# A change to a kernel

A Trainium2 kernel in raw Bass. Each change is traced through the code before it is run; then its result is given, and at the end why.

## The inputs

From the reference program:

~~~python
kernel_name = 'mk_gnn_resnorm_d4_gnn_r32_1c2ccd'
~~~

The reference program's inputs, by name, type and shape:

~~~text
x: float32 [50000, 64]
src: int32 [50000]
dst: int32 [50000]
edge_type_8: int32 [50000]
edge_weight1: float32 [50000, 1]
L1_gnn_W: float32 [8, 64, 64]
L2_gnn_eW1: float32 [129, 128]
L2_gnn_eb1: float32 [128]
L2_gnn_eW2: float32 [128, 128]
L2_gnn_eb2: float32 [128]
L2_gnn_nW1: float32 [192, 128]
L2_gnn_nb1: float32 [128]
L2_gnn_nW2: float32 [128, 64]
L2_gnn_nb2: float32 [64]
L3_gnn_W1: float32 [64, 64]
L3_gnn_b1: float32 [64]
L3_gnn_W2: float32 [64, 64]
L3_gnn_b2: float32 [64]
L3_gnn_W_emb: float32 [64, 64]
L3_gnn_b_emb: float32 [64]
~~~

## The kernel

This version passes the check below. Parts that the changes do not touch are left out, as marked.

~~~python
import itertools
import numpy as np
import concourse.bass as bass
from concourse import mybir
from contextlib import ExitStack
F32 = mybir.dt.float32
F16 = mybir.dt.float16
BF16 = mybir.dt.bfloat16
I32 = mybir.dt.int32
U16 = mybir.dt.uint16
ALU = mybir.AluOpType
ACT = mybir.ActivationFunctionType
AX = mybir.AxisListType
P = 128
N = 50000
D = 64
HID = 128
REL = 8
QUAD = 4
QUADS = 98
ROUNDS = QUADS // 2
QE = QUAD * P
FULLQ = N // QE
RESTQ = N - FULLQ * QE
T = QUADS * QUAD
NR = P * T
PADKEY = NR - 1
CH = 28
CHUNKS = T // CH
CROUNDS = CHUNKS // 2
CW = CH * D
# ... lines 32 to 40 left out
BL = 8
BH = 49
BANKS = 49
RING = 4
SLOTS = 8
UNIT = 28
# ... lines 47 to 50 left out
HELD = 128
# ... lines 52 to 55 left out
XR = 8
# ... lines 57 to 62 left out
WHELD = 64
# ... lines 64 to 74 left out
def rounds(eng, count, body, alone=1):
# ... lines 76 to 82 left out
def prepare(nc, K, src, dst, rel, ew, x, xp):
    with ExitStack() as ctx:
        def sb(name, shape, dt=F32):
            return ctx.enter_context(nc.sbuf_tensor(f"pre_{name}", shape, dt))
        sems = []
        def sem(name):
            sems.append(ctx.enter_context(nc.semaphore(f"pre_{name}")))
            return sems[-1]
        lists = (("src", src, PADKEY), ("dst", dst, PADKEY), ("rel", rel, 0), ("ew", ew, 0))
        raw = [sb(f"raw_{n}", [QUADS, QE], F32 if n == "ew" else I32) for n, _, _ in lists]
# ... lines 93 to 143 left out
        def _(dve):
# ... lines 145 to 157 left out
            nc.vector.tensor_copy(K["iota16"][:, :], iotai[:, 0:T])
# ... lines 159 to 168 left out
            for n, name in enumerate(("src", "dst", "rel", "ew")):
# ... lines 170 to 172 left out
                if n < 2:
                    high, low = K["high_" + name], K["low_" + name]
# ... lines 175 to 178 left out
                    nc.vector.tensor_copy(high[:, :, :], highi[:, :, :]).then_inc(s_v, 1)
# ... lines 180 to 209 left out
def flat(ap):
    return ap[:, :, :].rearrange("p j q -> p (j q)")
class Sorter:
    def __init__(self, nc, K, label, order, name, payload, listing):
        self.nc, self.K, self.label, self.order = nc, K, label, order
        self.listing, self.payload = listing, payload
        self.low, self.high = flat(K["low_" + name]), flat(K["high_" + name])
        self.s = {}
    def sem(self, name):
        if name not in self.s:
            self.s[name] = self.K["semaphore"](f"order_{name}")
        return self.s[name]
# ... lines 222 to 234 left out
        self.prior = sb("prior", [BH, T, BL], I32)
# ... lines 236 to 252 left out
        self.within = sb("within", [1, STEPS], I32)
# ... lines 254 to 256 left out
        self.p_k, self.p_ht, self.p_v = p_k, p_ht, p_v
        self.place = sb("place", [P, T, 4], I32)
        self.target = sb("target", [P, T], I32)
        self.rank = sb("rank", [P, T])
# ... lines 261 to 268 left out
    def step(self, dve, op):
        self.n += 1
        op.then_inc(self.sem("pre"), 1)
        dve.wait_ge(self.sem("pre"), self.n)
    def dve_digits(self, dve):
# ... lines 274 to 276 left out
        nc.vector.tensor_copy(self.low16[:, :], self.low).then_inc(self.sem("pre"), 1)
# ... lines 278 to 305 left out
    def counted(self, c, copy):
        return copy(self.counts[:, c * PARTT:(c + 1) * PARTT, :],
                    self.p_h[c % len(self.p_h)][0:BH, 0:PARTT * BL].rearrange("p (t l) -> p t l", l=BL))
    def act_counts(self, act, c):
        act.wait_ge(self.sem("ph"), c + 1)
        self.counted(c, self.nc.scalar.copy).then_inc(self.sem("counts"), 1)
    def dve_counts(self, dve, c):
        dve.wait_ge(self.sem("ph"), c + 1)
        self.counted(c, self.nc.vector.tensor_copy).then_inc(self.sem("counts"), 1)
    def dve_prefix(self, dve):
        nc, K = self.nc, self.K
# ... lines 317 to 322 left out
        self.nc.tensor.matmul(self.p_s[0:BH, 0:1], self.K["after"][0:BH, 0:BH], self.row[:, :],
                              start=True, stop=True).then_inc(self.sem("base"), 1)
    def dve_starts(self, dve):
        nc, K = self.nc, self.K
# ... lines 327 to 331 left out
        nc.vector.tensor_copy(self.prior[:, 0, :], self.starts[:, :]).then_inc(self.sem("pre"), 1)
# ... lines 333 to 338 left out
    def dve_split(self, dve):
# ... lines 340 to 343 left out
        nc.vector.tensor_copy(prior16[:, :, 1, :], self.upper).then_inc(self.sem("prior"), 1)
    def dve_passed(self, dve):
        nc, K = self.nc, self.K
        self.step(dve, nc.vector.tensor_scalar(self.endi[:, :], self.ends[:, :], -1.0, 0.0, ALU.add, ALU.max))
        self.step(dve, nc.vector.tensor_scalar(self.tilei[:, :], self.endi[:, :], 7, None, ALU.logical_shift_right))
        self.step(dve, nc.vector.tensor_tensor(self.lastb[:, :], self.tilei[:, :], K["bucket"][0:BH, :], ALU.add))
        self.step(dve, nc.vector.tensor_copy(self.endi[:, :], self.lastb[:, :]))
        nc.vector.tensor_scalar(self.groupi[:, 0:1], self.endi[:, BL - 1:BL], 4, None, ALU.logical_shift_right
                                ).then_inc(self.sem("pre"), 1)
        self.n += 1
        self.step(dve, nc.vector.tensor_scalar(self.groupi[:, 1:3], self.endi[:, BL // 2 - 1:BL:BL // 2], 3, None,
                                               ALU.logical_shift_right))
        nc.vector.tensor_scalar(self.group[:, :], self.groupi[:, :], 1.0, None, ALU.add).then_inc(self.sem("group"), 1)
        for l in range(BL):
            op = nc.vector.tensor_scalar(self.begun[:, l, :], K["batch"][0:BH, :], self.ends[:, l:l + 1], None,
                                         ALU.is_ge)
        op.then_inc(self.sem("group"), 1)
        for l in range(BL):
            nc.vector.tensor_scalar(self.passed[:, l, :], K["iota"][0:BH, :], self.lastb[:, l:l + 1], None,
                                    ALU.is_gt).then_inc(self.sem("passed"), 1)
    def pe_steps(self, pe):
        nc, K = self.nc, self.K
# ... lines 366 to 379 left out
    def dve_table(self, dve):
        nc, K, order = self.nc, self.K, self.order
# ... lines 382 to 394 left out
            self.step(dve, nc.vector.tensor_copy(order["keys"][:, part], self.p_j[half][:, 0:T]))
# ... lines 396 to 403 left out
        if "halves" in order:
# ... lines 405 to 412 left out
            halves = order["halves"][0:1, :, :]
            half_i = self.steps_i[:, :].rearrange("p (g k) -> p g k", k=HS)
            half_c = self.clipped[:, :].rearrange("p (g k) -> p g k", k=HS)
            nc.vector.tensor_scalar(halves[:, :, 0:1], half_i[:, :, HS - 1:HS], 1.0, None, ALU.add)
            self.step(dve, nc.vector.tensor_scalar(self.clipped[:, :], self.clipped[:, :], 2, None,
                                                   ALU.logical_shift_right))
            nc.vector.tensor_scalar(halves[:, :, 1:2], half_c[:, :, HS - 1:HS], 1.0, None, ALU.add
# ... lines 420 to 422 left out
        self.step(dve, nc.vector.tensor_scalar(self.clipped[:, :], self.clipped[:, :], 1 if "halves" in order else 3,
# ... lines 424 to 429 left out
        self.step(dve, nc.vector.tensor_copy(order["table"][:, :], self.steps_i[:, :]))
        self.step(dve, nc.vector.tensor_scalar(order["table"][:, :], order["table"][:, :], HELD - 1, None,
                                               ALU.bitwise_and))
        self.step(dve, nc.vector.tensor_scalar(order["table"][:, :], order["table"][:, :], 6, None,
                                               ALU.logical_shift_left))
        self.step(dve, nc.vector.tensor_scalar(self.within[:, :], self.within[:, :], 22 if "halves" in order else 23, None,
                                               ALU.logical_shift_left))
        nc.vector.tensor_tensor(order["table"][:, :], self.within[:, :], order["table"][:, :], ALU.bitwise_or
                                ).then_inc(self.sem("steps"), 1)
    def dve_payload(self, dve):
        nc, K, place = self.nc, self.K, self.place
        other, third, extra = self.payload
        nc.vector.tensor_copy(place[:, :, 0], flat(K[other])).then_inc(self.sem("place"), 1)
        nc.vector.scalar_tensor_tensor(out=place[:, :, 1], in0=self.low, scalar=float(P), in1=self.high,
                                       op0=ALU.mult, op1=ALU.add).then_inc(self.sem("place"), 1)
        if third == "rel":
            nc.vector.scalar_tensor_tensor(out=place[:, :, 2], in0=flat(K["src"]), scalar=float(REL),
                                           in1=flat(K["rel"]), op0=ALU.mult, op1=ALU.add
                                           ).then_inc(self.sem("place"), 1)
        else:
            nc.vector.tensor_copy(place[:, :, 2], flat(K[third])).then_inc(self.sem("place"), 1)
        if extra is None:
            nc.vector.memset(place[:, :, 3], 0).then_inc(self.sem("place"), 1)
        else:
            nc.vector.tensor_copy(place.bitcast(F32)[:, :, 3], flat(K[extra])).then_inc(self.sem("place"), 1)
    def dve_rank(self, dve, q):
# ... lines 456 to 458 left out
        if q >= 2:
            dve.wait_ge(self.sem("rank"), q - 1)
# ... lines 461 to 466 left out
        op.then_inc(self.sem("rank"), 1)
    def dve_unit(self, dve, u):
# ... lines 469 to 472 left out
        dve.wait_ge(self.sem("rank"), UQ * (u + 1))
# ... lines 474 to 480 left out
        nc.vector.scalar_tensor_tensor(out=self.pos[:, :], in0=self.first[:, :, 0], scalar=256.0,
                                       in1=self.rank[:, part], op0=ALU.mult, op1=ALU.add).then_inc(s_pos, 1)
# ... lines 483 to 493 left out
    def pe_spread(self, pe, q):
        n = len(self.p_k)
        if q >= n:
            pe.wait_ge(self.sem("rank"), q - n + 1)
# ... lines 498 to 508 left out
    def pe_lookup(self, pe, q):
# ... lines 510 to 512 left out
        if u >= len(self.p_v) and q % UQ == 0:
            pe.wait_ge(self.sem("pos"), 8 * (u - len(self.p_v)) + 1)
        for j in range(QUAD):
            t = q * QUAD + j
            at = (t % UNIT) * 2 * BL
# ... lines 518 to 537 left out
def order_sources(nc, K, sort, x, y):
    with ExitStack() as ctx:
        def sb(name, shape, dt=F32):
            return ctx.enter_context(nc.sbuf_tensor(f"s_{name}", shape, dt))
        def ps(name, shape):
            return ctx.enter_context(nc.psum_tensor(f"s_{name}", shape, F32))
        def sem(name):
            return sort.sem(name)
# ... lines 546 to 549 left out
        hot_high = [sb(f"hot_high{h}", [P, QUAD, P], F16) for h in range(2)]
        hot_low = [sb(f"hot_low{h}", [P, QUAD, T], F16) for h in range(2)]
        NX = 4
        LAG = 2
        xc = [sb(f"xc{h}", [P, HC, D]) for h in range(NX)]
# ... lines 555 to 567 stand in the diff
        rows = sb("rows", [9, HID])
        which = sb("which", [9, 3])
        s_bias = sem("bias")
        s_weights = K["semaphore"]("weights")
        s_xp = K["semaphore"]("x_padded")
        sort.p_steps = p_v[0]
        s_hot = sem("hot")
        s_deg = sem("deg")
        s_root = sem("root")
        s_max = sem("max")
        s_degree = sem("degree")
        s_y = sem("y")
        s_xin = [sem(f"xin{h}") for h in range(NX)]
        s_xout = [sem(f"xout{h}") for h in range(NX)]
        s_put = K["slots_dma"]
# ... lines 583 to 589 stand in the diff
        @block.gpsimd
        def _(pool):
            for t in range(T):
# ... lines 593 to 596 left out
        def _(sp):
            sp.wait_ge(s_xp, 16 * (XPARTS + 1))
            for c in range(HCHUNKS + LAG):
                if c < HCHUNKS:
# ... lines 601 to 609 left out
            for h in range(NX):
                sp.wait_ge(s_xout[h], 16 * (HCHUNKS // NX))
        @block.vector
        def _(dve):
# ... lines 614 to 616 left out
            sort.dve_prefix(dve)
            sort.dve_starts(dve)
            sort.dve_split(dve)
# ... lines 620 to 656 stand in the diff
                    if c == 0:
                        dve.wait_ge(s_degree, 3)
                    dve.wait_ge(s_xin[h], 16 * (c // NX + 1))
                    nc.vector.tensor_tensor(xc[h][:, :, :], xc[h][:, :, :],
# ... lines 661 to 670 stand in the diff
            summed, other = K["summed"]
            nc.vector.tensor_tensor(summed[:, :], summed[:, :], other[:, :], ALU.add)
            nc.vector.memset(K["ones3"][:, :], 1.0)
            b = 0
            def step(op):
                nonlocal b
                op.then_inc(s_bias, 1)
                b += 1
                dve.wait_ge(s_bias, b)
# ... lines 680 to 697 left out
            for b3 in range(3):
# ... lines 699 to 701 left out
                if b3 == 0:
                    step(nc.vector.tensor_scalar(rows[:, :], row16[:, :], which[:, 0:1], None, ALU.mult))
                else:
                    step(nc.vector.scalar_tensor_tensor(out=rows[:, :], in0=row16[:, :], scalar=which[:, b3:b3 + 1],
                                                        in1=rows[:, :], op0=ALU.mult, op1=ALU.add))
            step(nc.vector.tensor_copy(to[:, :], rows[:, :]))
        @block.tensor
        def _(pe):
            for c in range(PARTS):
                sort.pe_counts(pe, c)
            sort.pe_base(pe)
# ... lines 713 to 747 stand in the diff
        def ps(name, shape):
            return ctx.enter_context(nc.psum_tensor(f"{label}_{name}", shape, F32))
        sems = []
        def sem(name):
            sems.append(ctx.enter_context(nc.semaphore(f"stair_{name}")))
            return sems[-1]
        msgs = sb("msgs", [P, HELD * D])
        hot = [sb(f"hot{h}", [P, GS, P]) for h in range(2)]
        stage = [sb(f"stage{r}", [P, 512]) for r in range(RING)] if rows is None else None
        blank = sb("blank", [P, 512])
        if wide:
            ring = ps("ring", [P, 2 * RING * 512])
            nodes = K["iota"]
            spare = [ring[:, n * 512:(n + 1) * 512] for n in range(5, 8)]
            s_half = sem("half")
        else:
            ring = ps("ring", [P, RING * 512])
            nodes = ps("nodes", [P, 512])
            spare = [ps(f"spare{n}", [P, 512]) for n in range(3)]
        step = 2 * D if wide else D
        s_land = K["slots_dma"]
        before = K["landed"]()
# ... lines 770 to 779 left out
        if fresh is not None:
# ... lines 781 to 804 left out
            s_keys = sem("keys")
        if rows is not None:
            s_begun = sem("begun")
            if start is not None:
                s_rows = [sem(f"rows{c}") for c in range(ROWPARTS)]
# ... lines 810 to 815 left out
        if turned is not None:
            keyt = sb("keyt", [KS, 7, P], F16)
# ... lines 818 to 827 left out
        if sort is not None:
            sort.digits(sb)
# ... lines 830 to 835 stand in the diff
            y_to = y_out.rearrange("(p t) f -> p (t f)", p=P) if y_out is not None else None
            flat_x = [[msgs[:, (h * len(weights) + n) * 512:(h * len(weights) + n + 1) * 512]
                       for n in range(len(weights))] for h in range(2)]
            p_x = spare[1:1 + len(weights)] if finish is not None else [spare[1]]
            p_x2 = [p_x, [ring[:, 1024:1536], ring[:, 1536:2048]]] if finish is not None else [[spare[1]], [spare[2]]]
            p_o = [ring[:, h * 512:(h + 1) * 512] for h in range(2)]
            s_pflip = sem("pflip")
            s_flat = sem("flat")
# ... lines 844 to 847 left out
        if finish is not None:
            x_in, full = finish
# ... lines 850 to 868 left out
        def bank(m, count=1):
# ... lines 870 to 902 left out
        def _(pool):
            if fresh is not None:
                pool.wait_ge(s_index, 1)
            for i in range(T):
                if i >= HELD and i % SLOTS == 0:
                    pool.wait_ge(s_room, (i - HELD) // SLOTS + 1)
# ... lines 909 to 929 left out
        def _(sp):
            if fresh is not None:
                sp.dma_start(entry[:, :, :].rearrange("p t c -> p (t c)"),
                             fresh.rearrange("(p t) c -> p (t c)", p=P)).then_inc(s_list, 16)
# ... lines 934 to 956 left out
            if conv is not None:
                ends = list(itertools.accumulate(STORED))
                stores = 0
                def store(m, count):
                    sp.wait_ge(s_y, m + count)
                    if finish is None:
                        sp.dma_start(y_to[:, m * 512:(m + count) * 512], bank(m, count)).then_inc(s_yout, 16)
# ... lines 964 to 966 left out
                    sp.dma_start(to_full[0:112, part], bank(m, count)[0:112, :]).then_inc(s_yout, 16)
                    sp.dma_start(to_full[112:LASTP, part], bank(m, count)[112:LASTP, :]).then_inc(s_yout, 16)
                    last = min((m + count) * BL, LASTT) - m * BL
                    if last > 0:
                        sp.dma_start(full[LASTP * T + m * BL:LASTP * T + m * BL + last, :].rearrange(
                            "(a t) f -> a (t f)", a=1), bank(m, count)[LASTP:P, 0:last * D]).then_inc(s_yout, 16)
# ... lines 973 to 983 left out
            if normed is not None:
                for c in range(CHUNKS + 1):
                    if c < CHUNKS:
                        sp.wait_ge(s_norm, c + 1)
                        sp.dma_start(x_out[:, c * CW:(c + 1) * CW], rows[:, c * CW:(c + 1) * CW]).then_inc(s_xout, 16)
# ... lines 989 to 996 left out
        def _(dve):
# ... lines 998 to 1002 left out
            if fresh is not None:
# ... lines 1004 to 1006 left out
                for c in range(QUAD):
                    nc.vector.tensor_scalar(chosen[:, c, :], tiles_of[:, :], K["slots"][0:PART, c:c + 1], None,
                                            ALU.is_equal).then_inc(s_chosen, 1)
# ... lines 1010 to 1014 left out
                for half in range(2):
                    dve.wait_ge(s_pkeys, half + 1)
                    part = slice(half * T, (half + 1) * T)
                    nc.vector.scalar_tensor_tensor(out=order["keys"][:, part], in0=order["keys"][:, part],
                                                   scalar=float(-P), in1=spare[1 + half][:, 0:T],
# ... lines 1020 to 1022 left out
            for g in range(GROUPS):
                if g >= 2:
                    dve.wait_ge(s_group, g - 1)
                nc.vector.tensor_tensor(hot[g % 2][:, :, :], bc(nodes[:, 0:P].unsqueeze(1), [P, GS, P]),
                                        bc(order["keys"][:, g * GS:(g + 1) * GS].unsqueeze(2), [P, GS, P]),
                                        ALU.is_equal).then_inc(s_hot, 1)
                tiles = dve.value_load(order["gates"][0:1, g, 0:1], min_val=1, max_val=T)
                banks = dve.value_load(order["gates"][0:1, g, 1:2], min_val=1, max_val=BANKS)
                dve.wait_ge(s_ready, tiles)
# ... lines 1032 to 1037 stand in the diff
                        nc.vector.tensor_copy(extra16[:, :, a, :], extrat[:, :, :]).then_inc(s_parts, 1)
                        dve.wait_ge(s_parts, 2 * a + 1)
                        if a < 2:
# ... lines 1041 to 1043 left out
                if turned is not None and g == 2:
                    for half, (a, b) in enumerate(((0, 4), (4, 7))):
                        dve.wait_ge(s_pkeyt, half + 1)
                        nc.vector.tensor_copy(keyt[:, a:b, :], spare[1 + half][0:KS, 0:(b - a) * P].rearrange(
                            "p (k e) -> p k e", e=P)).then_inc(s_keyt, 1)
                if sort is not None:
# ... lines 1050 to 1060 left out
                        sort.dve_split(dve)
                    if g == 32:
                        dve.wait_ge(sort.sem("prior"), 1)
# ... lines 1064 to 1069 stand in the diff
                    nc.vector.tensor_reduce(var[m % 2][:, :], of_nodes(sq[m % 2]), AX.X, ALU.add).then_inc(s_var, 1)
                def inverse_of(m):
                    dve.wait_ge(s_std, m + 1)
                    nc.vector.reciprocal(rstd[m % NC][:, :], std[m % 2][:, :]).then_inc(s_rstd, 1)
                for m in range(BANKS):
# ... lines 1075 to 1079 left out
                    if finish is None:
                        nc.vector.scalar_tensor_tensor(out=of_nodes(bank(m)), in0=of_nodes(bank(m)), scalar=0.0,
                                                       in1=bc(K["dinv"][:, m * BL:(m + 1) * BL].unsqueeze(2), [P, BL, D]),
# ... lines 1083 to 1102 left out
            if normed is not None:
                dve.wait_ge(s_group, GROUPS)
                def spread_of(c):
# ... lines 1106 to 1108 left out
                    nc.vector.reciprocal(rstd[c % 2][:, :], std[:, :]).then_inc(s_rstd, 1)
# ... lines 1110 to 1125 left out
        def _(pe):
# ... lines 1127 to 1144 left out
            if wide:
                if fresh is not None:
# ... lines 1147 to 1154 left out
            if extra is not None:
                pe.wait_ge(s_list, 16)
                for c in range(QUAD):
                    mm = flip128(nc, spare[0][0:PART, c * P:(c + 1) * P],
                                 entry.bitcast(F32)[:, c * PART:(c + 1) * PART, 3], K["ident"][:, :])
                mm.then_inc(s_pextra, 1)
            for g in range(GROUPS):
                _, at = nc.values_load_multi_w_load_instructions(
                    order["table"][0:1, g * GS:(g + 1) * GS], [mybir.EngineType.PE], min_val=0,
                    max_val=((RING * BL - 1) * step << 16) + (HELD - 1) * D,
                    skip_runtime_bounds_check_because="both parts are masked to their rings before they are stored")
                pe.wait_ge(s_go, g + 1)
                for k in range(GS):
                    tile = nc.s_assert_within(
                        at[k] & 0xffff, 0, (HELD - 1) * D,
                        skip_runtime_bounds_check_because="the tile is masked to the ring before it is stored")
                    bucket = nc.s_assert_within(
                        at[k] >> 16, 0, (RING * BL - 1) * step,
                        skip_runtime_bounds_check_because="the bucket is masked to the ring before it is stored")
                    moved = msgs[:, bass.ds(tile, D)]
                    if wide:
                        moved = bc(moved.unsqueeze(1), [P, 2, D])
# ... lines 1177 to 1182 stand in the diff
                            mm = flip128(nc, spare[1 + half][0:KS, (k - a) * P:(k - a + 1) * P],
                                         order["keys"][:, k * KS:(k + 1) * KS], K["ident"][:, :])
                        mm.then_inc(s_pkeyt, 1)
# ... lines 1186 to 1192 left out
            if conv is not None:
                def flips(m):
                    pe.wait_ge(s_stage, BL * (m + 1))
                    if finish is not None:
# ... lines 1197 to 1199 left out
                    of = (bank(m),) if finish is None else (bank(m), x_held[m % XB][:, :])
# ... lines 1201 to 1221 left out
            if normed is not None:
                if wide:
                    pe.wait_ge(s_stage, BL * BANKS)
                for c in range(CHUNKS):
                    pe.wait_ge(s_norm, c + 1)
                    for n in range(NQ):
# ... lines 1228 to 1230 left out
                        for j in range(2):
                            at = (c * CH + n * QUAD + 2 * j) * D
# ... lines 1233 to 1236 left out
        def _(act):
# ... lines 1238 to 1245 left out
            halves = [0]
            def kept(r, h):
                return ring[:, (2 * r + h) * 512:(2 * r + h + 1) * 512].rearrange("p (t f) -> p t f", f=2 * D)[:, :, 0:D]
            def refill(r, of, s_done):
# ... lines 1250 to 1253 left out
                act.wait_ge(s_half, halves[0])
# ... lines 1255 to 1269 left out
            def bank_out(m):
# ... lines 1271 to 1283 left out
                for k in range(BL):
                    at = (r * BL + k) * step
                    nc.scalar.activation(held[:, k * D:(k + 1) * D], ring[:, at:at + D], ACT.Identity,
                                         scale=scale[:, m * BL + k:m * BL + k + 1]).then_inc(s_stage, 1)
# ... lines 1288 to 1310 left out
            for m in range(BANKS):
# ... lines 1312 to 1318 left out
                if wide and not begins:
# ... lines 1320 to 1324 left out
                if rows is not None:
# ... lines 1326 to 1329 left out
                    load_first(m + 2 * RING)
            if rows is None:
                for r in range(RING):
# ... lines 1333 to 1338 stand in the diff
                    if m == 0:
                        act.wait_ge(s_group, GROUPS)
# ... lines 1341 to 1350 left out
                def root_of(m):
# ... lines 1352 to 1354 left out
                    nc.scalar.activation(std[m % 2][:, :], var[m % 2][:, :], ACT.Sqrt, scale=1.0 / D,
# ... lines 1356 to 1367 left out
            if normed is not None:
# ... lines 1369 to 1376 left out
                def turned_out(c):
                    for n in range(NQ):
# ... lines 1379 to 1382 left out
                        nc.scalar.copy(flat_t[c % 2][:, n * QUAD * D:(n + 1) * QUAD * D],
                                       spare[1 + k % 2][:, 0:QUAD * D]).then_inc(s_turn, 1)
# ... lines 1385 to 1394 left out
def mlp_pass(nc, K, order, region, source, expanded, keyrows, ews, messages, sums, weights):
    with ExitStack() as ctx:
        def sb(name, shape, dt=F32):
            return ctx.enter_context(nc.sbuf_tensor(f"m_{name}", shape, dt))
        def ps(name, shape):
            return ctx.enter_context(nc.psum_tensor(f"m_{name}", shape, F32))
        sems = []
        def sem(name):
            sems.append(ctx.enter_context(nc.semaphore(f"mlp_{name}")))
            return sems[-1]
# ... lines 1405 to 1413 left out
        e1 = [piece(2), piece(3)]
        biased = [piece(4), piece(5)]
        e2 = [piece(6), piece(7)]
        ew = [region.bitcast(BF16)[0:9, 2 * (later + n * QE):2 * (later + n * QE) + QE] for n in range(8, 12)]
# ... lines 1418 to 1426 left out
        before = K["landed"]()
# ... lines 1428 to 1430 left out
        s_ew = [sem(f"ew{r}") for r in range(4)]
# ... lines 1432 to 1437 left out
        s_step = sem("step")
# ... lines 1439 to 1443 left out
        s_e1 = sem("e1")
# ... lines 1445 to 1542 left out
        def _(dve):
            nc.vector.memset(blank[:, :], 0.0).then_inc(s_blank, 1)
            nc.vector.tensor_copy(nodes[:, 0:P], K["iota"][:, 0:P]).then_inc(s_nodes, 1)
            def turned(g):
# ... lines 1547 to 1549 left out
                nc.vector.tensor_scalar(hot[g % HOTS][:, :, :].rearrange("p k e -> p (k e)"), keyrow[g % HOTS][:, :],
                                        K["slots"][:, 0:1], None, ALU.is_equal).then_inc(s_turned, 1)
# ... lines 1552 to 1570 left out
            def one_hots(g):
                if g >= HOTS:
                    dve.wait_ge(s_half, 2 * (g - HOTS) + 2)
                nc.vector.tensor_tensor(hot[g % HOTS][:, :, :], bc(nodes[:, 0:P].unsqueeze(1), [P, GS, P]),
                                        bc(order["keys"][:, g * GS:(g + 1) * GS].unsqueeze(2), [P, GS, P]),
                                        ALU.is_equal).then_inc(s_hot, 1)
# ... lines 1577 to 1581 left out
                    tiles = dve.value_load(order["halves"][0:1, e, 0:1], min_val=1, max_val=T)
# ... lines 1583 to 1589 left out
        def _(pe):
# ... lines 1591 to 1593 left out
            for g in range(GROUPS):
                _, at = nc.values_load_multi_w_load_instructions(
                    order["expand"][0:1, g * GS:(g + 1) * GS], [mybir.EngineType.PE], min_val=0,
                    max_val=((T - 1) * D << 16) + (RING * BL - 1) * D,
# ... lines 1598 to 1610 left out
            def turn(q):
# ... lines 1612 to 1614 left out
                at = q % (2 * XR) * QUAD * P
# ... lines 1616 to 1642 left out
            for g in range(GROUPS):
                _, at = nc.values_load_multi_w_load_instructions(
                    table[:, g * GS:(g + 1) * GS], [mybir.EngineType.PE], min_val=0,
                    max_val=((RING * QUAD - 1) * HID << 16) + (WHELD - 1) * HID,
# ... lines 1647 to 1663 left out
        def _(act):
# ... lines 1665 to 1682 left out
            def first(q):
# ... lines 1684 to 1686 left out
                nc.scalar.activation(e1[q % 2], p_1[:, :], ACT.Silu, bias=weights["b1"][:, 0:1]).then_inc(s_e1, 1)
# ... lines 1688 to 1717 left out
def place_and_relate(nc, K, sort, x, agg, x1, xw, wall):
    with ExitStack() as ctx:
        def sb(name, shape, dt=F32):
            return ctx.enter_context(nc.sbuf_tensor(f"d_{name}", shape, dt))
        def ps(name, shape):
            return ctx.enter_context(nc.psum_tensor(f"d_{name}", shape, F32))
        sems = []
        def sem(name):
            sems.append(ctx.enter_context(nc.semaphore(f"relate_{name}")))
            return sems[-1]
# ... lines 1728 to 1742 left out
        p_k = [ps("p_k", [P, QUAD, P])]
        p_ht = [ps("p_ht", [P, QUAD, P])]
        p_v = [ps("p_v", [P, 512])]
# ... lines 1746 to 1768 left out
        before = K["landed"]()
# ... lines 1770 to 1820 left out
        def _(dve):
# ... lines 1822 to 1826 left out
            def norm(c, n):
# ... lines 1828 to 1853 left out
                if n == 6:
                    dve.wait_ge(s_std, c + 1)
                    nc.vector.reciprocal(rstd[:, :], std[:, :]).then_inc(s_w, 1)
# ... lines 1857 to 1955 left out
def node_pass(nc, label, K, kind, ins, outs, weights=None, copy=None, turned=None):
    dense = kind in ("mlp", "conv1", "conv2")
    conv = kind in ("conv1", "conv2")
    normed = kind != "conv1"
    NQ = CH // QUAD
    NS = 2 * NQ
    with ExitStack() as ctx:
        def sb(name, shape, dt=F32):
            return ctx.enter_context(nc.sbuf_tensor(f"{label}_{name}", shape, dt))
        def ps(name, shape):
            return ctx.enter_context(nc.psum_tensor(f"{label}_{name}", shape, F32))
        sems = []
        def sem(name):
            sems.append(ctx.enter_context(nc.semaphore(f"node_{name}")))
            return sems[-1]
# ... lines 1971 to 1996 left out
        if turned is not None:
# ... lines 1998 to 2001 left out
            flat = [sb(f"flat{h}", [P, CW]) for h in range(2)]
# ... lines 2003 to 2027 left out
        def _(sp):
# ... lines 2029 to 2049 left out
            def store_turned(c, h):
                sp.wait_ge(s_t, (c + 1) * NQ)
                sp.dma_start(chunk_of(turned, c), flat[h][:, :]).then_inc(s_tout[h], 16)
# ... lines 2053 to 2092 left out
        def _(dve):
# ... lines 2094 to 2108 left out
            def scale(c, h):
                dve.wait_ge(s_std, c + 1)
                nc.vector.reciprocal(rstd[h][:, :], std[:, :]).then_inc(s_rstd if kind == "norm" else s_w, 1)
# ... lines 2112 to 2117 left out
            def scaled(c, h):
                dve.wait_ge(s_x3, c + 1)
                nc.vector.tensor_tensor(result[1][h][:, :, :], result[0][h][:, :, :],
                                        scale_of("dinv", c), ALU.mult).then_inc(s_done, 1)
# ... lines 2122 to 2131 left out
            def finish(c, h, n, written):
# ... lines 2133 to 2144 left out
            def body(i, first, last):
# ... lines 2146 to 2154 left out
                for h in range(2):
                    c = i * 2 + h
                    if not normed:
# ... lines 2158 to 2160 left out
                        nc.vector.tensor_tensor(result[0][h][:, :, :], value[h][:, :, :],
                                                scale_of("dinv", c), ALU.mult).then_inc(s_done, 1)
# ... lines 2163 to 2211 left out
        def _(act):
# ... lines 2213 to 2217 left out
            def root(c):
# ... lines 2219 to 2239 left out
            def out_of(i, k, first):
                m, c, h, b, n = place(i, k)
                act.wait_ge(s_q, m + 1)
                if n == 0 and not (first and k < NS):
                    act.wait_ge(s_c if normed else s_done, c - 1)
# ... lines 2245 to 2369 left out
def gnn(nc, x, src, dst, rel, ew, W, eW1, eb1, eW2, eb2, nW1, nb1, nW2, nb2, W1, b1, W2, b2, We, be, out):
    def table(name, rows=NR, width=D):
        return nc.dram_tensor(name, [rows, width], F32, kind="Internal").ap()
    xp = table("x_padded")
    y0 = table("y0")
    x1 = table("x1")
    x2 = table("x2")
    x2t = table("x2_turned")
# ... lines 2378 to 2380 left out
    xw = table("x_by_relation", NR * REL)
    listing = {n: nc.dram_tensor(f"list_{n}", [NR, 4], I32, kind="Internal").ap() for n in ("S", "D")}
# ... lines 2383 to 2388 left out
    with ExitStack() as ctx:
        def sb(name, shape, dt=F32):
            return ctx.enter_context(nc.sbuf_tensor(name, shape, dt))
        K = {name: sb(name, shape) for name, shape in (
            ("ident", [P, P]), ("before", [P, P]), ("after", [P, P]), ("iota", [P, STEPS]), ("slots", [P, QUAD]),
            ("bucket", [P, BL]), ("ones", [P, T]), ("eps", [P, 1]),
            ("dis", [P, T]), ("dinv", [P, T]), ("zero", [88, 2 * D]))}
# ... lines 2396 to 2404 left out
        K["iota16"] = sb("iota16", [P, T], F16)
# ... lines 2406 to 2411 left out
        orders = {n: {"index": {c: sb(f"index_{n}{c}", [P, T], I32) for c in columns},
# ... lines 2413 to 2415 left out
        orders["S"]["halves"] = sb("halves", [1, 2 * GROUPS, 2], U16)
        orders["S"]["half_banks"] = sb("half_banks", [1, BANKS, 2], U16)
        orders["S"]["expand"] = sb("expand", [1, STEPS], I32)
# ... lines 2419 to 2451 left out
                 (spread["2"][:, :], b2.partition_broadcast(P)), (spread["emb"][:, :], be.partition_broadcast(P)))
        K["loads"] = loads
# ... lines 2454 to 2460 stand in the diff
            order["prior16"] = prior16
        prepare(nc, K, src, dst, rel, ew, x, xp)
        sorts = {n: Sorter(nc, K, n.lower(), orders[n], key, payload, listing[n])
                 for n, key, payload in (("S", "src", ("dst", "src", "ew")), ("D", "dst", ("src", "rel", None)))}
        order_sources(nc, K, sorts["S"], xp, y0)
        stair_pass(nc, "e0", K, orders["S"], 0, y0, agg0, fresh=listing["S"], sort=sorts["D"], extra=ews, turned=keyrows)
        place_and_relate(nc, K, sorts["D"], xp, agg0, x1, xw, wall)
# ... lines 2468 to 2474 stand in the diff
        node_pass(nc, "n3", K, "mlp", [x2, sums2, x2t], [x3, y3],
                  weights={"Wx": wnx, "Wa": wna, "b1": bn1, "W": wn2, "b": bias16["n2"]})
        holding = ctx.enter_context(ExitStack())
        rows = holding.enter_context(nc.sbuf_tensor("rows_late", [P, T * D], F32))[:, :]
        stair_pass(nc, "e3", K, orders["D"], 0, y3, None, start=y3, scale=K["dinv"], rows=rows,
                   conv=([w1], spread["1"][:, :], y4), wide=True)
        stair_pass(nc, "e4", K, orders["D"], 0, y4, None, scale=K["dinv"], rows=rows,
                   conv=([w2, wemb], spread["2"][:, :], None), finish=(x3, out), wide=True)
_INS = ["x", "src", "dst", "edge_type_8", "edge_weight1", "L1_gnn_W", "L2_gnn_eW1", "L2_gnn_eb1",
# ... lines 2484 to 2502 left out
~~~

## The check

Each version is built for the chip and then run in the instruction-level simulator with its race detector on. The run must end, and the outputs must be finite and agree with the reference within bounds. A version can fail by a data race, a semaphore race, a deadlock, NaN or inf, wrong values, a read of memory that it has not written, or a refusal by the build. The simulator fills memory that was never written with NaN and refuses most reads of bytes that still belong to an earlier tile.

## Change 1, to the kernel above

~~~diff
--- before.py
+++ after.py
@@ -555,13 +555,15 @@
         p_k = [ps(f"p_k{h}", [P, QUAD, P]) for h in range(2)]
         p_ht = [ps(f"p_ht{h}", [P, QUAD, P]) for h in range(2)]
         p_v = [ps(f"p_v{h}", [P, 512]) for h in range(2)]
-        p_deg = [ps(f"p_deg{n}", [P, 512]) for n in range(2)]
+        p_deg = ps("p_deg", [P, 512])
+        p_base = ps("p_base", [P, 512])
         parts = [slice(c * PARTT, (c + 1) * PARTT) for c in range(PARTS)]
         sort.digits(sb)
         sort.histogram(sb, [hot_h[:, part, :] for part in parts], [hot_l[:, part, :] for part in parts], work,
-                       p_v, [p[:, :, :].rearrange("p a b -> p (a b)") for p in p_k], p_deg[0])
+                       p_v, [p[:, :, :].rearrange("p a b -> p (a b)") for p in p_k], p_base)
         sort.placing(sb, lambda t: hot_h[:, t, :], lambda u: hot_l[:, u * UNIT:(u + 1) * UNIT, :], p_k, p_ht, p_v)
         degree = sb("degree", [P, T])
+        present = sb("present", [P, T])
         part16 = sb("part16", [3, D], BF16)
         kept = sb("kept", [3, D])
         row16 = sb("row16", [9, HID], BF16)
@@ -583,7 +585,7 @@
         before = K["landed"]()
         inner = ctx.enter_context(ExitStack())
         block = inner.enter_context(nc.Block())
-        keys = ((flat(K["high_src"]), flat(K["low_src"])), (flat(K["high_dst"]), flat(K["low_dst"])))
+        high, low = flat(K["high_src"]), flat(K["low_src"])
         HCHUNKS = T // HC
         def half_chunk(table, c):
             return table.rearrange("(p t) f -> p (t f)", p=P)[:, c * HC * D:(c + 1) * HC * D]
@@ -620,37 +622,33 @@
             sort.dve_payload(dve)
             def degree_hots(m):
                 h = m % 2
-                high, low = keys[m // QUADS]
                 if m >= 2:
                     dve.wait_ge(s_deg, m - 1)
                 for j in range(QUAD):
-                    t = m % QUADS * QUAD + j
+                    t = m * QUAD + j
                     nc.vector.tensor_scalar(hot_high[h][:, j, :], K["iota16"][:, 0:P], high[:, t:t + 1], None,
                                             ALU.is_equal)
                     op = nc.vector.tensor_scalar(hot_low[h][:, j, :], K["iota16"][:, :], low[:, t:t + 1], None,
                                                  ALU.is_equal)
                 op.then_inc(s_hot, 1)
+            scaled = 0
             for q in range(QUADS):
                 sort.dve_rank(dve, q)
-                degree_hots(q)
+                if q < QUADS // 2:
+                    degree_hots(2 * q)
+                    degree_hots(2 * q + 1)
                 if (q + 1) % UQ == 0:
                     sort.dve_unit(dve, q // UQ)
-            dve.wait_ge(sem("prior"), 1)
-            sort.dve_passed(dve)
-            sort.dve_table(dve)
-            present = sort.rank
-            scaled = 0
-            for q in range(QUADS):
-                degree_hots(QUADS + q)
-                if q == 2:
-                    nc.vector.tensor_scalar(present[:, :], p_deg[0][:, 0:T], 0.5, None, ALU.is_gt).then_inc(s_degree, 1)
-                    nc.vector.tensor_scalar(degree[:, :], p_deg[0][:, 0:T], 1.0, None, ALU.max).then_inc(s_max, 1)
-                if q == 5:
+                if q == QUADS // 2 + 1:
+                    dve.wait_ge(s_deg, QUADS)
+                    nc.vector.tensor_scalar(present[:, :], p_deg[:, 0:T], 0.5, None, ALU.is_gt).then_inc(s_degree, 1)
+                    nc.vector.tensor_scalar(degree[:, :], p_deg[:, 0:T], 1.0, None, ALU.max).then_inc(s_max, 1)
+                if q == QUADS // 2 + 3:
                     dve.wait_ge(s_root, 1)
                     nc.vector.reciprocal(degree[:, :], degree[:, :]).then_inc(s_degree, 1)
                     dve.wait_ge(s_degree, 2)
                     nc.vector.tensor_tensor(K["dis"][:, :], degree[:, :], present[:, :], ALU.mult).then_inc(s_degree, 1)
-                if q >= 8 and q % 3 == 2 and scaled < HCHUNKS:
+                if q >= QUADS // 2 + 5 and q % 3 != 2 and scaled < HCHUNKS:
                     c = scaled
                     scaled += 1
                     h = c % NX
@@ -661,10 +659,9 @@
                                             bc(K["dis"][:, c * HC:(c + 1) * HC].unsqueeze(2), [P, HC, D]), ALU.mult
                                             ).then_inc(s_y, 1)
             assert scaled == HCHUNKS
-            dve.wait_ge(s_deg, 2 * QUADS)
-            nc.vector.tensor_scalar(K["dinv"][:, :], p_deg[1][:, 0:T], 1.0, None, ALU.add).then_inc(s_max, 1)
-            dve.wait_ge(s_root, 2)
-            nc.vector.reciprocal(K["dinv"][:, :], K["dinv"][:, :])
+            dve.wait_ge(sem("prior"), 1)
+            sort.dve_passed(dve)
+            sort.dve_table(dve)
             wemb, biases = K["residual"], K["biases"]
             dve.wait_ge(s_weights, 16 * len(K["loads"]))
             nc.vector.tensor_tensor(wemb[:, :], wemb[:, :], K["ident"][:, :], ALU.add)
@@ -713,35 +710,33 @@
             pe.wait_ge(sem("prior"), 1)
             def degree_sums(m):
                 pe.wait_ge(s_hot, m + 1)
-                q = m % QUADS
                 for j in range(QUAD):
-                    mm = nc.tensor.matmul(p_deg[m // QUADS][:, 0:T], hot_high[m % 2][:, j, :], hot_low[m % 2][:, j, :],
-                                          start=q == 0 and j == 0, stop=q == QUADS - 1 and j == QUAD - 1)
+                    mm = nc.tensor.matmul(p_deg[:, 0:T], hot_high[m % 2][:, j, :], hot_low[m % 2][:, j, :],
+                                          start=m == 0 and j == 0, stop=m == QUADS - 1 and j == QUAD - 1)
                 mm.then_inc(s_deg, 1)
             sort.pe_spread(pe, 0)
             for q in range(QUADS):
                 if q + 1 < QUADS:
                     sort.pe_spread(pe, q + 1)
                 sort.pe_lookup(pe, q)
-                degree_sums(q)
+                if q < QUADS // 2:
+                    degree_sums(2 * q)
+                    degree_sums(2 * q + 1)
             sort.pe_steps(pe)
-            for q in range(QUADS):
-                degree_sums(QUADS + q)
         @block.scalar
         def _(act):
             for c in range(PARTS):
                 sort.act_counts(act, c)
             for q in range(QUADS):
                 sort.act_hott(act, q)
-            act.wait_ge(s_max, 1)
-            nc.scalar.activation(degree[:, :], degree[:, :], ACT.Sqrt).then_inc(s_root, 1)
-            act.wait_ge(s_max, 2)
-            nc.scalar.activation(K["dinv"][:, :], K["dinv"][:, :], ACT.Sqrt).then_inc(s_root, 1)
+                if q == QUADS // 2 + 2:
+                    act.wait_ge(s_max, 1)
+                    nc.scalar.activation(degree[:, :], degree[:, :], ACT.Sqrt).then_inc(s_root, 1)
         inner.close()
         clear(nc, list(sort.s.values()))
         sort.forget()
 def stair_pass(nc, label, K, order, column, source, sums, fresh=None, sort=None, extra=None, turned=None,
-               start=None, scale=None, rows=None, normed=None, conv=None, finish=None, wide=False):
+               start=None, scale=None, rows=None, normed=None, conv=None, finish=None, wide=False, count=None):
     with ExitStack() as ctx:
         def sb(name, shape, dt=F32):
             return ctx.enter_context(nc.sbuf_tensor(f"{label}_{name}", shape, dt))
@@ -830,6 +825,15 @@
             sort.histogram(sb, [sb(f"part_h{r}", [P, PARTT, BH], BF16)[:, :, :] for r in range(2)],
                            [sb(f"part_l{r}", [P, PARTT, BL], BF16)[:, :, :] for r in range(2)], work,
                            spare[0:1], spare[1:3], spare[0])
+        if count is not None:
+            count_high, count_low = count
+            hot_high = [sb(f"hot_high{h}", [P, QUAD, P], F16) for h in range(2)]
+            hot_low = [sb(f"hot_low{h}", [P, QUAD, T], F16) for h in range(2)]
+            p_deg = spare[0]
+            s_counted = sem("counted")
+            s_deg = sem("deg")
+            s_degree = sem("degree")
+            s_root = sem("root")
         begins = start is not None or rows is not None
         if conv is not None:
             weights, bias, y_out = conv
@@ -1032,6 +1036,17 @@
                 dve.wait_ge(s_free, banks)
                 dve.wait_ge(s_hot, g + 1)
                 dve.sem_inc(s_go, 1)
+                if count is not None:
+                    for m in (2 * g, 2 * g + 1):
+                        if m >= 2:
+                            dve.wait_ge(s_deg, m - 1)
+                        for j in range(QUAD):
+                            t = m * QUAD + j
+                            nc.vector.tensor_scalar(hot_high[m % 2][:, j, :], K["iota16"][:, 0:P],
+                                                    count_high[:, t:t + 1], None, ALU.is_equal)
+                            op = nc.vector.tensor_scalar(hot_low[m % 2][:, j, :], K["iota16"][:, :],
+                                                         count_low[:, t:t + 1], None, ALU.is_equal)
+                        op.then_inc(s_counted, 1)
                 if extra is not None and g == 0:
                     dve.wait_ge(s_extrat, 1)
                     for a in range(3):
@@ -1064,6 +1079,11 @@
                         sort.dve_passed(dve)
                     if g == 35:
                         sort.dve_table(dve)
+            if count is not None:
+                dve.wait_ge(s_deg, QUADS)
+                nc.vector.tensor_scalar(K["dinv"][:, :], p_deg[:, 0:T], 1.0, None, ALU.add).then_inc(s_degree, 1)
+                dve.wait_ge(s_root, 1)
+                nc.vector.reciprocal(K["dinv"][:, :], K["dinv"][:, :])
             if conv is not None:
                 def variance_of(m):
                     dve.wait_ge(s_sq, m + 1)
@@ -1177,6 +1197,13 @@
                     mm = nc.tensor.matmul(ring[:, bass.ds(bucket, step)], hot[g % 2][:, k, :],
                                           moved, start=False, stop=False, skip_group_check=True)
                 mm.then_inc(s_group, 1)
+                if count is not None:
+                    for m in (2 * g, 2 * g + 1):
+                        pe.wait_ge(s_counted, m + 1)
+                        for j in range(QUAD):
+                            mm = nc.tensor.matmul(p_deg[:, 0:T], hot_high[m % 2][:, j, :], hot_low[m % 2][:, j, :],
+                                                  start=m == 0 and j == 0, stop=m == QUADS - 1 and j == QUAD - 1)
+                        mm.then_inc(s_deg, 1)
                 if turned is not None and g == 1:
                     for half, (a, b) in enumerate(((0, 4), (4, 7))):
                         for k in range(a, b):
@@ -1333,6 +1360,9 @@
                     act.wait_ge(s_store[r], 16 * ((BANKS - 1 - r) // RING + 1))
             if extra is not None:
                 act.wait_ge(s_extra, 48)
+            if count is not None:
+                act.wait_ge(s_degree, 1)
+                nc.scalar.activation(K["dinv"][:, :], K["dinv"][:, :], ACT.Sqrt).then_inc(s_root, 1)
             if conv is not None:
                 def flat_out(m):
                     act.wait_ge(s_pflip, m + 1)
@@ -2454,7 +2484,9 @@
         sorting = ctx.enter_context(ExitStack())
         def sorted_by(name, shape, dt=F32):
             return sorting.enter_context(nc.sbuf_tensor(name, shape, dt))
-        for name in ("src", "dst", "rel", "ew", "high_src", "low_src", "high_dst", "low_dst"):
+        for name in ("high_dst", "low_dst"):
+            K[name] = sb(name, [P, QUAD, QUADS])
+        for name in ("src", "dst", "rel", "ew", "high_src", "low_src"):
             K[name] = sorted_by(name, [P, QUAD, QUADS])
         prior16 = sorted_by("prior16", [BH, T, 2, BL], BF16)
         for order in orders.values():
@@ -2468,7 +2500,8 @@
         sorting.close()
         holding = ctx.enter_context(ExitStack())
         rows = holding.enter_context(nc.sbuf_tensor("rows", [P, T * D], F32))[:, :]
-        stair_pass(nc, "e1", K, orders["D"], 2, xw, None, fresh=listing["D"], start=x1, rows=rows, normed=(x2, x2t), wide=True)
+        stair_pass(nc, "e1", K, orders["D"], 2, xw, None, fresh=listing["D"], start=x1, rows=rows, normed=(x2, x2t),
+                   count=(flat(K["high_dst"]), flat(K["low_dst"])))
         mlp_pass(nc, K, orders["S"], rows, x2, x2s, keyrows, ews, messages, sums2,
                  weights={"W1": we1, "w1d": we1d16, "W2": we2, "b1": be1, "b2": be2})
         holding.close()
~~~

### Trace

1. Hunks in order.
- `order_sources` buffers: `p_deg` pair becomes `p_deg` and `p_base` (still two banks); new `present` [128,392] F32.
- `keys` becomes `high, low` of the source only.
- DVE: two degree hots per q for q < 49; the `s_degree`, `s_max` and `s_root` work moves into the rank loop; `dve_passed` and `dve_table` move after it; the dinv work is removed.
- PE: two `degree_sums` per q below 49. ACT: one Sqrt at q == 51; the second is removed.
- `stair_pass`: new `count`, with four F16 hot buffers, `p_deg = spare[0]`, and semaphores counted, deg, degree, root; DVE, PE and ACT blocks for it.
- `gnn`: `high_dst` and `low_dst` persist; e1 gains `count` and loses `wide=True`.

2. Banks in `order_sources`: p_k 2, p_ht 2, p_v 2, p_deg 1, p_base 1, which is 8. A [128,512] F32 tensor is 2 KiB per partition, one bank. The accumulation start is only at m == 0, j == 0 in a bank of its own, so no later start clears it.

3. Does the degree handshake close? For m = 0 and 1 DVE does not wait; m = 2 waits `s_deg` 1. PE waits `s_hot` m+1. The last pair, 96 and 97, is at q = 48. DVE at q = 50 waits `s_deg` 98. PE reaches that after `pe_spread(49)`, which with two p_k buffers waits rank 48, already posted. ACT waits `s_max` only after `act_hott(51)`, while DVE posts it at q = 50. No cycle appears in the printed waits.

4. Count of scaling trips: the old condition gave q = 8, 11, ..., 95, 30 trips at most. The new one covers q = 54..97, 44 values minus the 14 with remainder 2, 30 trips. Any HCHUNKS the old code satisfied still fits. `s_degree` reaches 1 at q = 50, 2 and 3 at q = 52, so the wait for 3 is met. `present` no longer aliases `sort.rank`, so an early write does not touch ranks.

5. Moved `dve_passed`: its removed wait `sem("prior")` is restated directly before it. `pe_steps` follows all the lookups, and `p_steps = p_v[0]` is reused in that same order on PE. The removed `s_deg` 2*QUADS and `s_root` 2 waits go with the removed dinv work.

6. Counting in e1: DVE at g uses m = 2g and 2g+1, needing `s_deg` 2g-1 and 2g, which PE posts in group g-1. PE group g needs `s_go` g+1, which DVE posts before the hots. The last m is 97 at g = 48, matching GROUPS = 49 and the `halves` shape. DVE then waits `s_deg` 98, writes dinv, ACT waits `s_degree` 1, and DVE waits `s_root` 1. That chain closes. GpSimd is not involved, and PE alone writes `p_deg`. Both matmul operands are F16 in SBUF.

7. Persistence: `high_dst` and `low_dst` are allocated with `sb` in the outer context before the sorted tensors, under the names `Sorter` reads. Closing `sorting` leaves them alive. `prepare` still writes them before the first read. The SBUF total cannot be formed, as several allocations are left out.

8. What does the loss of `wide` do? `step = 2 * D if wide else D` becomes 64 and the ring becomes `[P, RING * 512]`, 2048 columns in four banks. `nodes` becomes a PSUM tensor of one bank and the spares three, so all eight banks are in use. e1 still reads `orders["D"]`.

9. Who encodes that table? `dve_table` shifts `self.within` left by `22 if "halves" in order else 23`. Only `orders["S"]["halves"]` is set. PE takes the bucket offset as `at[k] >> 16`. So S has within*64 and D within*128. The wide bound of (32-1)*128 matches the latter; e3 and e4 still use D wide. The diff does not touch this shift, and no printed line gives D a second table.

10. Could `within` already be halved for D? The S bound in non-wide e0 is 31*64 = 1984, so S's `within` runs over 0..31. The other shift that depends on "halves", 1 or 3, acts on `clipped`, not on `within`. The lines that make `within` are left out, but the wide ring with e1, e3 and e4 needs a pitch of 128, because `kept` and the ACT reads use `(r * BL + k) * step` with step 128. The pitch of 128 in D's table stands.

11. Run PE in e1. Bucket 0 goes to column 0. Bucket 1 goes to 128, where ACT expects it at 64. Bucket 4 goes to 512, physical bank 1, although it belongs to logical bank 0. Bucket 8 goes to 1024, bank 2. Bucket 15 goes to 1920, bank 3. Bucket 16 goes to 2048, past the ring; 31 goes to 3968..4031. The declared maximum is 1984, with the runtime check skipped, so the build has only the declared range to look at.

12. Are those writes ordered? DVE waits `s_free` for `banks` logical banks, then `s_go`. With about 128 edges per bucket and 16 steps per group (STEPS itself is left out), groups 0 and 1 cover roughly buckets 0..15, gated by the first banks only. PE then writes physical banks 1..3 while ACT may still be filling those under a later `s_free` count. The gate protects a bank that PE is not writing. The exact `s_free` increments are left out.

13. Next trips, bucket 16 onwards: if `nodes` follows `ring`, columns 2048..2111 are `nodes[:, 0:64]`. DVE builds hot[g] from `nodes[:, 0:P]` after `s_group` g-1, meaning group g-2 is done; group g-1 may still be running on PE. Nothing orders that PE write with the DVE read. The Trainium skill's PSUM page says a TensorE write and a VectorE read in one bank and quadrant at once collide and must be held apart by semaphore. Buckets 20..23 fall at 2560 onwards, on `spare[0]`, the new `p_deg`, if it is next.

14. Even without a report, sums would land in wrong columns and x2 would be wrong. An out-of-bounds refusal at bucket 16 is also possible, but the writes inside the ring that go to a wrong bank, buckets 4..15, come earlier.

15. Ranking: the D table's pitch of 128 against a ring of pitch 64 is certain on every schedule. Its first expected symptom is PE touching PSUM banks whose gate was not awaited, against ACT and then DVE: a data race. An out-of-bounds report or wrong values are the alternatives. The count logic itself looks sound. The forecast is failure by a data race.

Verdict before the run: it fails with a data race (chance of passing: 4 in 100).

### Result

The version failed with a data race.

~~~text
PsumBankConflict: PSUM bank conflict (core 0): PE WRITE(e1_ring) and the earlier Activation WRITE(e1_ring) both use PSUM bank 1, partitions 0-31, and nothing orders them: the earlier instruction is Activation instruction #801 and engine PE is only synchronized with Activation instructions through #800.
Prior Instruction I-49135 : ACT TensorCopy wait:S[stair_rows0]>=16 out=[dt.float32@e1_ring_set+512:[[2048, 128], [1, 512]]] in=[dt.float32@rows_set+512:[[25088, 128], [1, 512]]]  update:S[stair_free]++1
Current Instruction I-36662 :  PE Matmult out=[dt.float32@e1_ring_set:R[PE_tmp_36660][[2048, 128], [1, 64]]] in=[dt.float32@e1_msgs_set:R[PE_tmp_36654][[8192, 128], [1, 64]], dt.float32@e1_hot0_set+1408:[[2048, 128], [1, 128]]] start_tensor_calc=False stop_tensor_calc=False tile_size=(128, 128) tile_position=(0, 0) 
~~~

## Trying a fix

Steps 8 to 11 found it: `e1` has `step` 64, but D's table stores within shifted by 23, a pitch of 128. PE wrote `e1_ring` PSUM bank 1 against ACT `I-49135`, which was refilling offset 512. Wide `e3` and `e4` need 128, so `e1` must decode with shift 17.

~~~diff
--- before.py
+++ after.py
@@ -761,4 +761,5 @@
             spare = [ps(f"spare{n}", [P, 512]) for n in range(3)]
         step = 2 * D if wide else D
+        bucket_at = 16 if wide or "halves" in order else 17
         s_land = K["slots_dma"]
         before = K["landed"]()
@@ -1182,5 +1183,5 @@
                 _, at = nc.values_load_multi_w_load_instructions(
                     order["table"][0:1, g * GS:(g + 1) * GS], [mybir.EngineType.PE], min_val=0,
-                    max_val=((RING * BL - 1) * step << 16) + (HELD - 1) * D,
+                    max_val=((RING * BL - 1) * step << bucket_at) + (HELD - 1) * D,
                     skip_runtime_bounds_check_because="both parts are masked to their rings before they are stored")
                 pe.wait_ge(s_go, g + 1)
@@ -1190,5 +1191,5 @@
                         skip_runtime_bounds_check_because="the tile is masked to the ring before it is stored")
                     bucket = nc.s_assert_within(
-                        at[k] >> 16, 0, (RING * BL - 1) * step,
+                        at[k] >> bucket_at, 0, (RING * BL - 1) * step,
                         skip_runtime_bounds_check_because="the bucket is masked to the ring before it is stored")
                     moved = msgs[:, bass.ds(tile, D)]
~~~

Within times 128 at bit 16 is within times 64 at bit 17, so `e1` gets offsets 0 to 1984, and each bucket stays in the bank its gate covers. Bit 16 is zero and the tile part ends at 8128, so nothing is lost. S and the wide passes keep shift 16. The remaining risk lies in left-out lines: the narrow path with rows and normed, and any other use of `spare[0]` beside the new count. A pass is likely. Chance of passing: 77 in 100.

The patched version passed the check.

The pass confirms that decoding D's table with shift 17 in narrow `e1` cures the fault: it adds no wait, and `e1` stays narrow with its count. The word "refilling" above is inexact: `I-49135` copies `rows` offset 512 to ring offset 512, which is the first fill of bank 1. The wider `max_val` was not tested apart from the decode. The narrow path with `rows` and `normed` rests partly on left-out lines, but it passed here; the patched version was not run on a chip. The encoding in `dve_table` could be changed instead, with the wide decode adapted.

## Why change 1 failed

The pitch decoded from a precomputed offset table has to equal the pitch of the ring it indexes: otherwise sums land in wrong columns, and the gates, which count logical banks, do not cover the banks that PE writes. The pitches can be read from the code; that PE and ACT must be ordered per bank × quadrant is in the Trainium skill's PSUM page. Before the change `e1` was wide, so both pitches were 128. A chip would be harmed: possible `PSUM_COLLISION`, and sums in wrong columns on any schedule.

The trace in hindsight. The forecast was right, by the right cause; steps 9 to 12 decided it.

Two supports are wrong. Step 6 says 97 at g = 48 is "matching GROUPS = 49 and the `halves` shape"; that shape is `[1, 2 * GROUPS, 2]` and gives no value for `GROUPS`. Step 10 also names `kept` as using `(r * BL + k) * step`; only the ACT reads do, and `kept` takes the same pitch of 128 from its `f=2 * D`.

Step 12's `s_free` increments were left out; the message shows one for a filled bank. Step 13's overlap with `nodes` and `spare[0]` depended on placement and was not shown by the run. The patched version lacks it, since its last offset, 1984, plus 64 columns ends at the ring's 2048. The pass supports steps 2 to 7 on the counting and shows that the SBUF total fits, for the simulator and build only.

To carry over. When a pass switches between narrow and wide PSUM layouts, check that the pitch it decodes from its precomputed offset table matches the new `step`; either the stored offsets or their decoding can be adapted.
